# Latent attention over a context followed by a group-routed mixture of experts

A Trainium2 kernel in raw Bass, and a series of changes to it. Each change is traced through the code, then its result is given.

The kernel handles 1024 tokens as eight tiles of 128, with one instruction stream per engine and semaphores ordering the streams. PE projects and scores into eight PSUM banks, ACT exponentiates and copies, and DVE takes maxima, normalises and picks eight of 64 experts per token in a software-pipelined tile loop. Pool then scatters token rows into `xe_table` in DRAM, and once the full `spread` count has arrived SP loads them back, two experts per DMA. PE, ACT and DVE run the experts two at a time in a four-stage pipeline, and Pool adds the results into four `sums` tensors, which DVE finally adds onto `x`. Two `warm` calls on PE multiply `bd` into `bank[0]`, and no instruction uses those products.

## The inputs

The reference program's inputs, by name, type and shape:

~~~text
x: float32 [4, 256, 256]
ctx_512: float32 [4, 64, 64]
L0_xattn_Wq: float32 [2048, 256]
L0_xattn_w_kc_q: float32 [16, 128, 192]
L0_xattn_w_kc_kv: float32 [16, 128, 64]
L0_xattn_W_qr: float32 [16, 192, 64]
L0_xattn_W_kr: float32 [16, 64, 64]
L0_xattn_Wo: float32 [256, 2048]
L0_ffn_router_weight: float32 [64, 256]
L0_ffn_e_bias: float32 [64]
L0_ffn_w_gate: float32 [64, 256, 88]
L0_ffn_w_up: float32 [64, 256, 88]
L0_ffn_w_down: float32 [64, 88, 256]
L0_ffn_sh_gate: float32 [256, 88]
L0_ffn_sh_up: float32 [256, 88]
L0_ffn_sh_down: float32 [88, 256]
~~~

## The kernel

This version passes the check below. Parts that the changes do not touch are left out, as marked.

~~~python
import concourse.bass as bass
from concourse import mybir
from contextlib import ExitStack
P = 128
BATCH, SEQ, DIM = 4, 256, 256
TOK = BATCH * SEQ
TILES = TOK // P
TPB = SEQ // P
KEYS, DC = 64, 64
HEADS, HK, DQ, RK = 16, 128, 192, 64
PAIRS = HEADS // 2
QC = 2
QP = DQ // QC
CH = DIM // P
EXP, GRP, EPG = 64, 8, 8
TOPG, TOPK, FF = 4, 8, 88
CAP = 128
SCALE = 2.5
EPS = 1e-5
OUTS = 4
NSUM = 4
TABLE = [m % 4 if m < 48 else m % 3 if m < 60 else m % 2 for m in range(EXP)]
CLOSING = (3, 2, 0, 1)
BIG = 3.0e38
PICKED = 2048.0
FAR = CAP - PICKED
NOROW = 2.0 * EXP * CAP
ROW = DIM + EXP + 4
C_NUM = DIM + EXP
C_IDENT = 0
C_KEY = C_IDENT + P
C_TOK = C_KEY + EXP
C_COS = C_TOK + TILES
C_SIN = C_COS + DC
C_TRI = C_SIN + DC
C_ALL = C_TRI + P
def program(nc, a, out, dbg):
    f32, f16, u32 = mybir.dt.float32, mybir.dt.float16, mybir.dt.uint32
    ALU, ACT, AX = mybir.AluOpType, mybir.ActivationFunctionType, mybir.AxisListType
    ctx = ExitStack()
    with ctx:
        def sb(name, shape, dt=f32):
            return ctx.enter_context(nc.sbuf_tensor(name, shape, dt))
        def sem(name):
            return ctx.enter_context(nc.semaphore(name))
        xe_table = nc.dram_tensor("xe_table", (EXP * CAP, ROW), f32, kind="Internal").ap()
        sums = [nc.dram_tensor(f"sums{s}", (TOK + CAP, DIM), f32, kind="Internal").ap() for s in range(NSUM)]
# ... lines 48 to 58 left out
        def view(base, off, *dims):
            n = 1
            for d in dims:
                n *= d
            ap = base[:, off:off + n]
            if len(dims) == 2:
                ap = ap.rearrange("p (a b) -> p a b", b=dims[1])
            if len(dims) == 3:
                ap = ap.rearrange("p (a b c) -> p a b c", b=dims[1], c=dims[2])
            if len(dims) == 4:
                ap = ap.rearrange("p (a b c d) -> p a b c d", b=dims[1], c=dims[2], d=dims[3])
            return ap
# ... lines 71 to 85 left out
        WG = EPG * CH * 2 * FF
        WD = EPG * DIM
        WSLOTS = 4
# ... lines 89 to 96 left out
        XS = 3
# ... lines 98 to 102 left out
        YS = 4
        ysb = [view(v_flat, 2560 + s * 512, 2, DIM) for s in range(YS)]
        sg_sh = view(v_flat, 4608, 512)
        SLOT = GRP * ROW
        acc = [view(g_flat, 2 * SLOT, TILES, DIM), view(g_flat, SLOT, TILES, DIM), view(g_flat, 0, TILES, DIM),
               view(v_flat, 5120, TILES, DIM)]
        at = [0]
        def take(*dims):
            n = 1
            for d in dims:
                n *= d
            v = view(small, at[0], *dims)
            at[0] += n
            return v
        rmax, rsum = take(2, HEADS), take(2, HEADS)
        stats, mv = take(TILES, 6), take(TILES, 2)
        veps, lnv, rs0, rs1, rstd = take(TILES), take(TILES), take(TILES), take(TILES), take(TILES)
        ebias = take(EXP)
        el, sc = take(EXP), take(EXP)
        s0 = take(EXP + 1)
        pair = take(GRP, EPG * (EPG - 1) // 2)
        gsum = take(2 * GRP)
        top4 = take(2 * 8)
        msk = take(EXP)
        rep = take(EXP + 1)
        top8, key8 = take(8), take(TOPK)
        wsum = take(TILES)
        mark_sb = take(1)
        key, keys = take(EXP), take(EXP)
        shw = view(region, 25536, 2 * CH, FF)
        shd = view(region, 24064, DIM)
        rw = view(region, 25216, CH, EXP)
        pick16 = region[:, 24320:24576].bitcast(f16).rearrange("p (t e) -> p t e", e=EXP)
        assert at[0] <= 2048
        rows8 = sb("rows8", [P, TILES * TOPK], u32)
        ident = const[:, C_IDENT:C_IDENT + P]
        bank = [ctx.enter_context(nc.psum_tensor(f"bank{i}", [P, 512], f32)) for i in range(8)]
        names = ("ld_const ld_x ld_ctx ld_wqr0 ld_wqr1 ld_wkr ld_wkcq0 ld_wkcq1 ld_wq0 ld_wq1 ld_wkv ld_wo ld_router ld_sh ld_empty "
                 "wkr_zero near_spread filled zeroed ctx_roped bd_zero zero_ok num_ok prep_mm prep_act prep_dve stats1 rstd1 hn1 "
                 "scores nmax expd probs pt pt_sb attn x_ok stats2 rstd2 hn2 "
                 "hn2T hn2T_sb logits elog pick slot_read rows weights spread "
                 "sh_gu sh_act sh_h sh_dn sh_added "
                 "tx xt_ok gu silu h th ht_ok dn y_ok "
                 "added outd d_chain a_chain small_ok").split()
        S = {n: sem(n) for n in names}
        s_w = [sem(f"ld_expert{s}") for s in range(WSLOTS)]
        s_xe = [[sem(f"ld_rows{s}_{pr}") for pr in range(4)] for s in range(XS)]
        s_sum = [sem(f"summed{s}") for s in range(NSUM)]
        s_acc = [[sem(f"ld_sums{s}_{q}") for q in range(OUTS)] for s in range(NSUM)]
        def sums_after(m, s):
            return 16 * TABLE[:max(m, 0)].count(s)
        block = ctx.enter_context(nc.Block())
        TPV = 2 * PAIRS
# ... lines 156 to 159 left out
        NI = len(items)
        NV = NI - 4 - TPV
# ... lines 162 to 164 left out
        def out_by(n):
            a = sum(by_act[:n + 1])
            return a, n + 1 - a
        def move_out(eng, kind, j, n, copy, done):
            b = bank[bank_of[n]]
            if kind == "K":
                eng.wait_ge(S["bd_zero"], 1)
                src = b[:, 0:256].rearrange("p (b k) -> p b k", b=BATCH)
                copy(bd[0:DC, :, 0, :], src[0:DC])
# ... lines 174 to 191 left out
        def _(sp):
            for j in range(2):
# ... lines 194 to 196 left out
                if j == 0:
                    sp.dma_start(ctx_sb[:, :, :], a["ctx"]).then_inc(S["ld_ctx"], 16)
                    sp.dma_start(const[:, :], a["const"]).then_inc(S["ld_const"], 16)
            sp.wait_ge(S["wkr_zero"], 1)
            for h2 in range(2):
                hs = slice(h2 * RK, (h2 + 1) * RK)
                sp.dma_start(wkr[hs, :, h2, :], a["wkr"][hs]).then_inc(S["ld_wkr"], 16)
            for j in range(2):
                hs = slice(8 * j, 8 * j + 8)
# ... lines 206 to 214 left out
            for i in range(EPG):
                sp.dma_start(xe_table[i * GRP * CAP:(i + 1) * GRP * CAP, :].rearrange("(s g) m -> s g m", g=GRP),
                             empty.unsqueeze(1).to_broadcast([P, GRP, ROW])).then_inc(S["filled"], 16)
            sp.wait_ge(S["zero_ok"], 1)
            for s in range(NSUM):
                sp.dma_start(sums[s].rearrange("(t p) m -> p t m", p=P),
                             zeros.unsqueeze(1).to_broadcast([P, TILES + 1, DIM])).then_inc(S["zeroed"], 16)
            def load_weights(n):
                i, pr = n // 4, n % 4
                s, gs = i % WSLOTS, slice(2 * pr, 2 * pr + 2)
                sp.dma_start(wgu_sb[s][:, gs], a["wgu"][i, :, gs]).then_inc(s_w[s], 16)
                sp.dma_start(wdn_sb[s][0:FF, gs], a["wdn"][i, :, gs]).then_inc(s_w[s], 16)
            def load_rows(n):
                i, pr = n // 4, n % 4
                gs = slice(2 * pr, 2 * pr + 2)
                src = xe_table[i * GRP * CAP:(i + 1) * GRP * CAP, :].rearrange("(s g) m -> s g m", g=GRP)
                sp.dma_start(xe[i % XS][:, gs, :], src[:, gs, :]).then_inc(s_xe[i % XS][pr], 16)
            sp.wait_ge(S["prep_mm"], NI)
            sp.dma_start(shd[0:FF, :], a["shd"]).then_inc(S["ld_sh"], 16)
            for n in range(3 * 4):
                load_weights(n)
            sp.wait_ge(S["attn"], TILES)
            for n in range(3 * 4, 4 * 4):
                load_weights(n)
            sp.wait_ge(S["spread"], 16 * TILES * TOPK)
            for n in range(4 * XS):
                load_rows(n)
            LAG = 3
            for n in range(EXP // 2):
# ... lines 244 to 247 left out
                if m >= 0 and m + 4 * XS < EXP // 2:
                    for s in range(NSUM):
                        sp.wait_ge(s_sum[s], sums_after(2 * m + 2, s))
                    load_rows(m + 4 * XS)
            for s in CLOSING:
                for r in range(NSUM) if s != CLOSING[0] else ():
                    sp.wait_ge(s_sum[r], sums_after(EXP - EPG, r))
                sp.wait_ge(s_sum[s], sums_after(EXP, s))
                for q in range(OUTS):
                    ts = slice(q * TILES // OUTS, (q + 1) * TILES // OUTS)
                    sp.dma_start(acc[s][:, ts, :],
                                 sums[s][0:TOK, :].rearrange("(t p) m -> p t m", p=P)[:, ts, :]).then_inc(s_acc[s][q], 16)
            for q in range(OUTS):
                ts = slice(q * TILES // OUTS, (q + 1) * TILES // OUTS)
                sp.wait_ge(S["added"], (NSUM - 1) * OUTS + q + 1)
                sp.dma_start(out.rearrange("(t p) m -> p t m", p=P)[:, ts, :], x[:, ts, :]).then_inc(S["outd"], 16)
            sp.wait_ge(S["outd"], 16 * OUTS)
        @block.tensor
        def _(pe):
            mm, tr = nc.tensor.matmul, nc.tensor.transpose
            def settle(n):
                act, dve = out_by(n)
                pe.wait_ge(S["prep_act"], act)
                if dve:
                    pe.wait_ge(S["prep_dve"], dve)
            def scores(t):
                if t >= 2:
                    pe.wait_ge(S["expd"], t - 1)
                for half in range(2):
                    if t == 0:
                        settle(NV - 5 if half == 0 else NV - 1)
                    for c in range(CH):
                        last = mm(bank[2 * (t % 2) + half][:, :], hnT[:, c, t * P:(t + 1) * P],
                                  g_sb[:, c, t // TPB, 4 * half:4 * half + 4, :].rearrange("p a b -> p (a b)"),
                                  start=(c == 0), stop=(c == CH - 1))
                last.then_inc(S["scores"], 1)
            def warm(count):
                for w in range(count):
                    mm(bank[0][:, :], bd[:, 0].rearrange("p h k -> p (h k)"),
                       bd[:, :, :, :].rearrange("p b h k -> p (b h k)"), start=True, stop=True)
            pe.wait_ge(S["bd_zero"], 1)
            warm(3)
            seen = set()
            for n, (kind, j) in enumerate(items):
                b = bank[bank_of[n]]
                if n == NV:
                    scores(0)
                if n == NV + 8:
                    scores(1)
                if n >= 8:
                    settle(n - 8 if n < NV else max(n - 4, NV - 1))
                first = kind not in seen
                seen.add(kind)
                if kind == "K":
                    pe.wait_ge(S["ctx_roped"], 1)
                    pe.wait_ge(S["ld_const"], 16)
                    for c in range(2):
# ... lines 305 to 339 left out
                if kind == "H":
                    pe.wait_ge(S["hn1"], 2 * j + 2)
                    for q in range(2):
                        for c in range(CH):
# ... lines 344 to 350 left out
                if kind == "V":
                    p, bp = j // 2, j % 2
                    for q in range(2):
                        last = mm(b[:, q * DIM:(q + 1) * DIM],
                                  bd[:, 2 * bp + q, :, :].rearrange("p h k -> p (h k)"),
                                  f_sb[:, p, :], start=True, stop=True)
                last.then_inc(S["prep_mm"], 1)
            def turn_probs(t):
                pe.wait_ge(S["probs"], t + 1)
                if t:
                    pe.wait_ge(S["pt_sb"], 2 * t)
                for half in range(2):
                    if t == 0:
                        settle(NI - 4 + half)
                    for q in range(4):
                        p = 4 * half + q
                        last = tr(bank[4 + half][:, q * P:(q + 1) * P], p_sb[:, t % 2, p * P:(p + 1) * P], ident)
                    last.then_inc(S["pt"], 1)
            def attend(t, half):
                if half == 0 and t:
                    pe.wait_ge(S["x_ok"], t)
                if half == 0 and t >= 3:
                    pe.wait_ge(S["slot_read"], t - 2)
                if t == 0:
                    settle(NI - 1)
                pe.wait_ge(S["pt_sb"], 2 * t + 1 + half)
                for p in range(4 * half, 4 * half + 4):
                    last = mm(bank[6][:, 0:DIM], pt_sb[:, t % 2, p, :], v_sb[:, t // TPB, p, :],
                              start=(p == 0), stop=(p == PAIRS - 1))
                return last
            turned, routed = [0], [0]
            def bank7_read():
                if turned[0]:
                    pe.wait_ge(S["hn2T_sb"], turned[0])
                if routed[0]:
                    pe.wait_ge(S["elog"], routed[0])
            def turn_hn2(t):
                pe.wait_ge(S["hn2"], t + 1)
                bank7_read()
                for c in range(CH):
                    last = tr(bank[7][:, c * P:(c + 1) * P], hn[:, t, c * P:(c + 1) * P], ident)
                last.then_inc(S["hn2T"], 1)
                turned[0] = t + 1
            def route_logits(t):
                bank7_read()
                if t == 0:
                    pe.wait_ge(S["ld_router"], 32)
                for c in range(CH):
                    last = mm(bank[7][:, 256:256 + EXP], hnT[:, c, t * P:(t + 1) * P], rw[:, c, :],
                              start=(c == 0), stop=(c == CH - 1))
                last.then_inc(S["logits"], 1)
                routed[0] = t + 1
            def slot_numbers(t):
                pe.wait_ge(S["pick"], t + 1)
                if t >= TILES - 2:
                    pe.wait_ge(S["slot_read"], t)
                    pe.wait_ge(S["x_ok"], TILES)
                o = bank[6][:, 256:256 + EXP]
                last = mm(o, near16[:, :], pick16[:, t, :], start=True, stop=(t == 0))
                for q in range(t):
                    last = mm(o, ones16[:, :], pick16[:, q, :], start=False, stop=(q == t - 1))
                return last
            def shared_gate_up(half):
                if half == 0:
                    pe.wait_ge(S["ld_sh"], 32)
                    pe.wait_ge(S["expd"], TILES)
                pe.wait_ge(S["hn2T_sb"], 4 * half + 4)
                for gu in range(2):
                    for c in range(CH):
                        last = mm(bank[2 * half + gu][0:FF, :], shw[:, gu * CH + c, :],
                                  hnT[:, c, half * 512:(half + 1) * 512], start=(c == 0), stop=(c == CH - 1))
                last.then_inc(S["sh_gu"], 1)
# ... lines 423 to 452 left out
            def turn_rows(n):
                i, pr = n // 4, n % 4
                pe.wait_ge(s_xe[i % XS][pr], 16 * (i // XS + 1))
                if n >= 2:
                    pe.wait_ge(S["xt_ok"], n - 1)
                for q in range(2):
                    for c in range(CH):
                        last = tr(bank[n % 2][:, (q * CH + c) * P:(q * CH + c + 1) * P],
                                  xe[i % XS][:, 2 * pr + q, c * P:(c + 1) * P], ident)
                last.then_inc(S["tx"], 1)
            def gate_up(n):
                i, pr = n // 4, n % 4
                if pr == 0:
                    pe.wait_ge(s_w[i % WSLOTS], 16 * EPG * (i // WSLOTS + 1))
                pe.wait_ge(S["xt_ok"], n + 1)
                if n >= 2:
                    pe.wait_ge(S["h"], n - 1)
                for q in range(2):
                    for c in range(CH):
                        last = mm(bank[2 + n % 2][:, q * 2 * FF:(q + 1) * 2 * FF], xt[n % 2][:, q, c, :],
                                  wgu_sb[i % WSLOTS][:, 2 * pr + q, c, :], start=(c == 0), stop=(c == CH - 1))
                last.then_inc(S["gu"], 1)
            def turn_hidden(n):
                pe.wait_ge(S["h"], n + 1)
                if n >= 2:
                    pe.wait_ge(S["ht_ok"], n - 1)
                for q in range(2):
                    last = tr(bank[4 + n % 2][0:FF, q * CAP:(q + 1) * CAP], hw[n % 2][:, q, :], ident)
                last.then_inc(S["th"], 1)
            def down(n):
                i, pr = n // 4, n % 4
                pe.wait_ge(S["ht_ok"], n + 1)
                if n >= 2:
                    pe.wait_ge(S["y_ok"], n - 1)
                for q in range(2):
                    last = mm(bank[6 + n % 2][:, q * DIM:(q + 1) * DIM], ht[n % 2][0:FF, q, :],
                              wdn_sb[i % WSLOTS][0:FF, 2 * pr + q, :], start=True, stop=True)
                last.then_inc(S["dn"], 1)
            pe.wait_ge(S["sh_added"], TILES // 2)
            pe.wait_ge(S["slot_read"], TILES)
            pe.wait_ge(S["near_spread"], 1)
            warm(7)
            NP = EXP // 2
            for n in range(NP + 3):
                if n < NP:
                    turn_rows(n)
                if 2 <= n < NP + 2:
                    turn_hidden(n - 2)
                if 1 <= n < NP + 1:
                    gate_up(n - 1)
                if n >= 3:
                    down(n - 3)
        @block.scalar
        def _(act):
            A = nc.scalar.activation
            nc.scalar.preload_act_table_set("natural_log_exp_and_others")
            def copy_out(o, i):
                return A(o, i, ACT.Copy)
            def rsqrt_seed(ts, ready, n, done):
                act.wait_ge(ready, n)
                A(lnv[:, ts], veps[:, ts], ACT.Ln, scale=-2.0).then_inc(S["a_chain"], 1)
                act.wait_ge(S["a_chain"], n)
                A(rs0[:, ts], lnv[:, ts], ACT.Exp, scale=-0.5).then_inc(done, 1)
            def exp_scores(t, h0=0, h1=HEADS):
                if h0 == 0:
                    act.wait_ge(S["nmax"], t + 1)
                    if t >= 2:
                        act.wait_ge(S["pt"], 2 * (t - 1))
                for h in range(h0, h1):
                    last = A(p_sb[:, t % 2, h * KEYS:(h + 1) * KEYS],
                             bank[2 * (t % 2) + h // 8][:, h % 8 * KEYS:(h % 8 + 1) * KEYS], ACT.Exp,
                             bias=rmax[:, t % 2, h:h + 1], accum_out=rsum[:, t % 2, h:h + 1])
                if h1 == HEADS:
                    last.then_inc(S["expd"], 1)
            for n, (kind, j) in enumerate(items):
                if n == 11:
                    rsqrt_seed(slice(0, TILES), S["stats1"], 1, S["rstd1"])
                if by_act[n]:
                    act.wait_ge(S["prep_mm"], n + 1)
                    move_out(act, kind, j, n, copy_out, S["prep_act"])
                if n >= NV and by_act[n]:
# ... lines 534 to 537 left out
            for t in range(TILES + 1):
# ... lines 539 to 554 left out
                      ACT.Copy).then_inc(S["hn2T_sb"], 1)
                if t + 2 < TILES:
                    exp_scores(t + 2, 0, 8)
                if t >= 1:
                    act.wait_ge(S["logits"], t)
                    if t >= 2:
                        act.wait_ge(S["pick"], t - 1)
                    A(el, bank[7][:, 256:256 + EXP], ACT.Exp, scale=-1.0).then_inc(S["elog"], 1)
                if t + 2 < TILES:
                    exp_scores(t + 2, 8, 16)
            for half in range(2):
                act.wait_ge(S["sh_gu"], half + 1)
                if half:
                    act.wait_ge(S["sh_h"], half)
                A(sg_sh[0:FF, :], bank[2 * half][0:FF, :], ACT.Silu).then_inc(S["sh_act"], 1)
            def rows_out(n):
                act.wait_ge(S["tx"], n + 1)
                if n >= 2:
                    act.wait_ge(S["gu"], n - 1)
                A(xt[n % 2], bank[n % 2][:, :].rearrange("p (q c s) -> p q c s", q=2, c=CH),
                  ACT.Copy).then_inc(S["xt_ok"], 1)
            def hidden_out(n):
                act.wait_ge(S["th"], n + 1)
                if n >= 2:
                    act.wait_ge(S["dn"], n - 1)
                A(ht[n % 2][0:FF], bank[4 + n % 2][0:FF, 0:2 * CAP].rearrange("p (q s) -> p q s", q=2),
                  ACT.Copy).then_inc(S["ht_ok"], 1)
            def silu(n):
                act.wait_ge(S["gu"], n + 1)
                if n >= 2:
                    act.wait_ge(S["h"], n - 1)
                A(sg[n % 2], bank[2 + n % 2][:, 0:4 * FF].rearrange("p (q u f) -> p q u f", q=2, u=2)[:, :, 0, :],
                  ACT.Silu).then_inc(S["silu"], 1)
            NP = EXP // 2
            for n in range(NP + 2):
                if n < NP:
                    rows_out(n)
                if n >= 2:
                    hidden_out(n - 2)
                if 1 <= n < NP + 1:
                    silu(n - 1)
        @block.vector
        def _(dve):
            V = nc.vector
            n_chain = [0]
            def then(ins):
                n_chain[0] += 1
                ins.then_inc(S["d_chain"], 1)
                dve.wait_ge(S["d_chain"], n_chain[0])
            def mark(ins):
                n_chain[0] += 1
                ins.then_inc(S["d_chain"], 1)
                return n_chain[0]
            def after(value):
                dve.wait_ge(S["d_chain"], value)
            V.memset(bd[:, :, :, :], 0.0).then_inc(S["bd_zero"], 1)
            V.memset(wkr, 0.0).then_inc(S["wkr_zero"], 1)
            V.memset(zeros, 0.0).then_inc(S["zero_ok"], 1)
            V.memset(ones16[:, :], 1.0)
            V.memset(hn[:, :, C_NUM:ROW], 0.0)
            V.memset(top4, BIG)
            V.memset(s0[:, EXP:EXP + 1], 1e-20)
            V.memset(rep[:, EXP:EXP + 1], -BIG)
            then(V.memset(gsum, BIG))
            dve.wait_ge(S["ld_ctx"], 16)
            dve.wait_ge(S["ld_const"], 16)
            V.tensor_copy(near16[:, :], const[:, C_TRI:C_TRI + P])
            V.tensor_copy(hn[:, :, C_NUM].bitcast(u32), const[:, C_TOK:C_TOK + TILES])
            cosv, sinv = const[:, C_COS:C_COS + DC], const[:, C_SIN:C_SIN + DC]
            hd = DC // 2
            for c in range(2):
                V.tensor_tensor(kvt[:, c, 0:hd], ctx_sb[:, c, hd:DC], sinv[:, 0:hd], ALU.mult)
                V.tensor_tensor(kvt[:, c, hd:DC], ctx_sb[:, c, 0:hd], sinv[:, hd:DC], ALU.mult)
                then(V.tensor_tensor(kvr[:, c, 0:DC], ctx_sb[:, c, :], cosv, ALU.mult))
                then(V.tensor_tensor(kvr[:, c, 0:DC], kvr[:, c, 0:DC], kvt[:, c, :], ALU.add))
                last = V.tensor_copy(kvr[:, c, DC:2 * DC], kvr[:, c, 0:DC])
            last.then_inc(S["ctx_roped"], 1)
            def ln_stats(t):
                then(V.bn_stats(stats[:, t, :], x[:, t, :]))
                return V.bn_aggr(mv[:, t, :], stats[:, t, :])
            def refine(ts):
                then(V.tensor_tensor(rs1[:, ts], rs0[:, ts], veps[:, ts], ALU.mult))
                then(V.tensor_tensor(rs1[:, ts], rs1[:, ts], rs0[:, ts], ALU.mult))
                then(V.scalar_tensor_tensor(rstd[:, ts], rs1[:, ts], 1.5, rs0[:, ts], ALU.add, ALU.mult))
            dve.wait_ge(S["ld_x"], 16)
            for t in range(TILES):
                last = ln_stats(t)
            then(last)
            V.tensor_scalar(veps, mv[:, :, 1], EPS, -0.5, ALU.add, ALU.mult).then_inc(S["stats1"], 1)
            dve.wait_ge(S["rstd1"], 1)
            refine(slice(0, TILES))
            for t in range(TILES):
                V.tensor_scalar(hn[:, t, 0:DIM], x[:, t, :], mv[:, t, 0:1], rstd[:, t:t + 1],
                                ALU.subtract, ALU.mult).then_inc(S["hn1"], 1)
            def softmax_max(t, half):
                if half == 0:
                    dve.wait_ge(S["scores"], t + 1)
                    if t >= 2:
                        dve.wait_ge(S["expd"], t - 1)
                last = V.tensor_reduce(rmax[:, t % 2, 8 * half:8 * half + 8],
                                       bank[2 * (t % 2) + half][:, :].rearrange("p (h k) -> p h k", h=8),
                                       AX.X, ALU.max, negate=True)
                if half == 1:
                    last.then_inc(S["nmax"], 1)
            heads = p_sb.rearrange("p b (h k) -> p b h k", h=HEADS)
            for n, (kind, j) in enumerate(items):
                if not by_act[n]:
                    dve.wait_ge(S["prep_mm"], n + 1)
                    move_out(dve, kind, j, n, V.tensor_copy, S["prep_dve"])
                if n == NV:
                    softmax_max(0, 0)
                    softmax_max(0, 1)
                if n == NV + 13:
                    dve.wait_ge(S["expd"], 1)
                    then(V.reciprocal(rsum[:, 0, :], rsum[:, 0, :]))
                    V.tensor_tensor(heads[:, 0], heads[:, 0],
                                    rsum[:, 0, :].unsqueeze(2).to_broadcast([P, HEADS, KEYS]),
                                    ALU.mult).then_inc(S["probs"], 1)
                if n == NV + 8:
                    softmax_max(1, 0)
                    softmax_max(1, 1)
            for t in range(TILES + 3):
                at1 = t - 1 if 1 <= t <= TILES else None
                pk = t - 2 if 2 <= t < TILES + 2 else None
                pl = t - 3 if t >= 3 else None
                nm = t + 1 if t + 1 < TILES else None
                mx = t + 2 if t + 2 < TILES else None
                if t:
                    dve.wait_ge(S["attn"], t)
                if pl is not None:
                    num = bank[6][:, 256:256 + EXP]
                    q = mark(V.scalar_tensor_tensor(key, num, -float(GRP), const[:, C_KEY:C_KEY + EXP],
                                                    ALU.mult, ALU.add))
                if at1 is not None:
                    V.tensor_tensor(x[:, at1, :], x[:, at1, :], bank[6][:, 0:DIM], ALU.add).then_inc(S["x_ok"], 1)
                if pl is not None:
                    after(q)
                    V.scalar_tensor_tensor(keys, num, FAR, key, ALU.is_lt, ALU.mult).then_inc(S["slot_read"], 1)
                if at1 is not None:
                    dve.wait_ge(S["x_ok"], at1 + 1)
                    a1 = mark(V.bn_stats(stats[:, at1, :], x[:, at1, :]))
                if pl is not None:
                    dve.wait_ge(S["slot_read"], pl + 1)
                    q = mark(V.max(key8, keys))
                if at1 is not None:
                    after(a1)
                    a1 = mark(V.bn_aggr(mv[:, at1, :], stats[:, at1, :]))
                if pl is not None:
                    after(q)
                    V.tensor_scalar(rows8[:, pl * TOPK:(pl + 1) * TOPK], key8, -1.0, NOROW, ALU.mult, ALU.add
                                    ).then_inc(S["rows"], 1)
                if at1 is not None:
                    after(a1)
                    V.tensor_scalar(veps[:, at1:at1 + 1], mv[:, at1, 1:2], EPS, -0.5, ALU.add, ALU.mult
                                    ).then_inc(S["stats2"], 1)
                if pk is not None:
                    dve.wait_ge(S["elog"], pk + 1)
                    p = mark(V.tensor_scalar_add(s0[:, 0:EXP], el, 1.0))
                if pk is not None:
                    after(p)
                    p = mark(V.reciprocal(s0[:, 0:EXP], s0[:, 0:EXP]))
# ... lines 716 to 726 left out
                if nm is not None:
                    dve.wait_ge(S["expd"], nm + 1)
                    n = mark(V.reciprocal(rsum[:, nm % 2, :], rsum[:, nm % 2, :]))
                if pk is not None:
                    after(p)
                    p = mark(V.tensor_reduce(gsum[:, 0:GRP], pair, AX.X, ALU.max))
                if nm is not None:
                    after(n)
                    V.tensor_tensor(heads[:, nm % 2], heads[:, nm % 2],
                                    rsum[:, nm % 2, :].unsqueeze(2).to_broadcast([P, HEADS, KEYS]),
                                    ALU.mult).then_inc(S["probs"], 1)
                if at1 is not None:
                    dve.wait_ge(S["rstd2"], at1 + 1)
                    ts = slice(at1, at1 + 1)
                    a1 = mark(V.scalar_tensor_tensor(rs1[:, ts], rs0[:, ts], veps[:, ts], rs0[:, ts],
                                                     ALU.mult, ALU.mult))
                if pk is not None:
                    after(p)
                    p = mark(V.max(top4[:, 0:8], gsum[:, 0:GRP]))
                if at1 is not None:
                    after(a1)
                    a1 = mark(V.scalar_tensor_tensor(rstd[:, ts], rs1[:, ts], 1.5, rs0[:, ts], ALU.add, ALU.mult))
                if pk is not None:
                    after(p)
                    p = mark(V.match_replace(rep[:, 0:2 * GRP], top4.rearrange("p (a b) -> p a b", b=8)[:, :, 0:TOPG],
                                             gsum, -BIG))
                if at1 is not None:
                    after(a1)
                    V.tensor_scalar(hn[:, at1, 0:DIM], x[:, at1, :], mv[:, at1, 0:1], rstd[:, at1:at1 + 1],
                                    ALU.subtract, ALU.mult).then_inc(S["hn2"], 1)
                if pk is not None:
                    after(p)
                    p = mark(V.scalar_tensor_tensor(msk.rearrange("p (g e) -> p g e", g=GRP),
                                                    rep[:, 0:GRP].unsqueeze(2).to_broadcast([P, GRP, EPG]), -BIG, g,
                                                    ALU.is_equal, ALU.mult))
                if mx is not None:
                    softmax_max(mx, 0)
                if pk is not None:
                    after(p)
                    p = mark(V.max(top8, msk))
                if mx is not None:
                    softmax_max(mx, 1)
                if pk is not None:
                    after(p)
                    p = mark(V.match_replace(rep[:, 0:EXP], top8, msk, -BIG))
                if pk is not None:
                    after(p)
                    V.tensor_single_scalar(pick16[:, pk, :], rep[:, 0:EXP], -BIG, ALU.is_equal).then_inc(S["pick"], 1)
                    then(V.scalar_tensor_tensor(s0, rep, -BIG, s0, ALU.is_equal, ALU.mult,
                                                accum_out=wsum[:, pk:pk + 1]))
                    then(V.reciprocal(wsum[:, pk:pk + 1], wsum[:, pk:pk + 1]))
                    V.tensor_scalar(hn[:, pk, DIM:DIM + EXP], s0[:, 0:EXP], wsum[:, pk:pk + 1], SCALE,
                                    ALU.mult, ALU.mult).then_inc(S["weights"], 1)
            for half in range(2):
                dve.wait_ge(S["sh_act"], half + 1)
                V.tensor_tensor(h_sh[0:FF, half * 512:(half + 1) * 512], sg_sh[0:FF, :], bank[2 * half + 1][0:FF, :],
                                ALU.mult).then_inc(S["sh_h"], 1)
            for j in range(TILES // 2):
                dve.wait_ge(S["sh_dn"], j + 1)
                b = bank[(4, 5, 2, 3)[j]]
                V.tensor_tensor(x[:, 2 * j:2 * j + 2, :], x[:, 2 * j:2 * j + 2, :],
                                b[:, :].rearrange("p (t m) -> p t m", t=2), ALU.add).then_inc(S["sh_added"], 1)
            def hidden(n):
                i, pr = n // 4, n % 4
                dve.wait_ge(S["silu"], n + 1)
                if n >= 2:
                    dve.wait_ge(S["th"], n - 1)
                for q in range(2):
                    g = 2 * pr + q
                    last = V.scalar_tensor_tensor(
                        hw[n % 2][:, q, :], sg[n % 2][:, q, :],
                        xe[i % XS][:, g, DIM + GRP * g + i:DIM + GRP * g + i + 1],
                        bank[2 + n % 2][:, (2 * q + 1) * FF:(2 * q + 2) * FF], ALU.mult, ALU.mult)
                last.then_inc(S["h"], 1)
            def y_out(n):
                dve.wait_ge(S["dn"], n + 1)
                for s in range(NSUM):
                    if sums_after(2 * (n - YS + 1), s) > 0:
                        dve.wait_ge(s_sum[s], sums_after(2 * (n - YS + 1), s))
                V.tensor_copy(ysb[n % YS], bank[6 + n % 2][:, :].rearrange("p (q m) -> p q m", q=2)
                              ).then_inc(S["y_ok"], 1)
            def add_sums(k, q):
                s, ts = CLOSING[k], slice(q * TILES // OUTS, (q + 1) * TILES // OUTS)
                dve.wait_ge(s_acc[s][q], 16)
                if k:
                    dve.wait_ge(S["added"], (k - 1) * OUTS + q + 1)
                V.tensor_tensor(x[:, ts, :], x[:, ts, :], acc[s][:, ts, :], ALU.add).then_inc(S["added"], 1)
            NP = EXP // 2
            for n in range(1, NP + 3):
                if n < NP + 1:
                    hidden(n - 1)
                if n >= 3:
                    y_out(n - 3)
                q = n - (NP + 3 - OUTS)
                if q >= 0:
                    add_sums(0, q)
            for k in range(1, NSUM):
                for q in range(OUTS):
                    add_sums(k, q)
        @block.gpsimd
        def _(pool):
            G = nc.gpsimd
            pool.wait_ge(S["filled"], 16 * EPG)
            for t in range(TILES):
                pool.wait_ge(S["rows"], t + 1)
                pool.wait_ge(S["weights"], t + 1)
                for m in range(t * TOPK, (t + 1) * TOPK):
                    if m == TILES * TOPK - 5:
                        G.memset(mark_sb, 0.0).then_inc(S["near_spread"], 1)
                    G.indirect_dma_start(
                        out=xe_table[:, :], out_offset=bass.IndirectOffsetOnAxis(ap=rows8[:, m:m + 1], axis=0),
                        in_=hn[:, t, :], in_offset=None,
                        bounds_check=EXP * CAP - 1, oob_is_err=False).then_inc(S["spread"], 16)
            pool.wait_ge(S["zeroed"], 16 * NSUM)
            for n in range(EXP // 2):
                i, pr = n // 4, n % 4
                pool.wait_ge(S["y_ok"], n + 1)
                for q in range(2):
                    m = 2 * n + q
                    s = TABLE[m]
                    if sums_after(m, s):
                        pool.wait_ge(s_sum[s], sums_after(m, s))
                    G.indirect_dma_start(
                        out=sums[s][:, :],
                        out_offset=bass.IndirectOffsetOnAxis(
                            ap=xe[i % XS][:, 2 * pr + q, C_NUM:C_NUM + 1].bitcast(u32), axis=0),
                        in_=ysb[n % YS][:, q, :], in_offset=None, compute_op=ALU.add).then_inc(s_sum[s], 16)
def constants():
    import numpy as np
    c = np.zeros((P, C_ALL), np.float32)
    c[:, C_IDENT:C_IDENT + P] = np.eye(P)
    e = np.arange(EXP)
    c[:, C_KEY:C_KEY + EXP] = NOROW - ((e % EPG) * GRP * CAP + e // EPG) - GRP * PICKED
    c[:, C_TOK:C_TOK + TILES] = np.arange(P)[:, None] + P * np.arange(TILES)
    inv = (1.0 / np.float32(10000.0) ** (np.arange(0, DC, 2, dtype=np.float32) / np.float32(DC))).astype(np.float32)
    fr = np.arange(KEYS, dtype=np.float32)[:, None] * inv[None, :]
    cos, sin = np.repeat(np.cos(fr), 2, -1), np.repeat(np.sin(fr), 2, -1)
    sin[:, :DC // 2] *= -1.0
    c[:, C_COS:C_COS + DC] = np.tile(cos, (P // KEYS, 1))
    c[:, C_SIN:C_SIN + DC] = np.tile(sin, (P // KEYS, 1))
    c[:, C_TRI:C_TRI + P] = np.triu(np.ones((P, P)), 1) - PICKED * np.eye(P)
    return c
def empty_row():
    import numpy as np
    r = np.zeros((P, ROW), np.float32)
    r[:, C_NUM] = (TOK + np.arange(P)).astype(np.uint32).view(np.float32)
    return r
def kernel(**inputs):
# ... lines 875 to 878 left out
    def pack(w):
        e, r, c = w.shape
        return w.reshape(GRP, EPG, r // P, P, c).transpose(1, 3, 0, 2, 4)
    gate, up = pack(v["ffn_w_gate"]), pack(v["ffn_w_up"])
    d = {
# ... lines 884 to 894 left out
        "ebias": np.tile(v["ffn_e_bias"].reshape(1, EXP), (P, 1)),
# ... lines 896 to 902 left out
    for name, arr in d.items():
        arr = np.ascontiguousarray(arr)
        arrays[f"in_{name}"] = arr
        aps[name] = nc.dram_tensor(f"in_{name}", arr.shape, mybir.dt.float32, kind="ExternalInput").ap()
    out = nc.dram_tensor("out", (TOK, DIM), mybir.dt.float32, kind="ExternalOutput").ap()
# ... lines 908 to 911 left out
~~~

## The check

Each version is built for the chip and then run in the instruction-level simulator with its race detector on. The run must end, and the outputs must be finite and agree with the reference within bounds. A version can fail by a data race (a PSUM bank conflict among them), a semaphore race, a deadlock, NaN or inf, wrong values, a read of memory that it has not written, or a refusal by the build. The simulator fills memory that was never written with NaN and refuses most reads of bytes that still belong to an earlier tile.

## Change 1, to the kernel above

~~~diff
--- before.py
+++ after.py
@@ -18,6 +18,7 @@
 SCALE = 2.5
 EPS = 1e-5
 OUTS = 4
+WARM = 3
 NSUM = 4
 TABLE = [m % 4 if m < 48 else m % 3 if m < 60 else m % 2 for m in range(EXP)]
 CLOSING = (3, 2, 0, 1)
@@ -127,7 +128,6 @@
         rep = take(EXP + 1)
         top8, key8 = take(8), take(TOPK)
         wsum = take(TILES)
-        mark_sb = take(1)
         key, keys = take(EXP), take(EXP)
         shw = view(region, 25536, 2 * CH, FF)
         shd = view(region, 24064, DIM)
@@ -138,7 +138,7 @@
         ident = const[:, C_IDENT:C_IDENT + P]
         bank = [ctx.enter_context(nc.psum_tensor(f"bank{i}", [P, 512], f32)) for i in range(8)]
         names = ("ld_const ld_x ld_ctx ld_wqr0 ld_wqr1 ld_wkr ld_wkcq0 ld_wkcq1 ld_wq0 ld_wq1 ld_wkv ld_wo ld_router ld_sh ld_empty "
-                 "wkr_zero near_spread filled zeroed ctx_roped bd_zero zero_ok num_ok prep_mm prep_act prep_dve stats1 rstd1 hn1 "
+                 "wkr_zero filled zeroed ctx_roped bd_zero zero_ok num_ok prep_mm prep_act prep_dve stats1 rstd1 hn1 "
                  "scores nmax expd probs pt pt_sb attn x_ok stats2 rstd2 hn2 "
                  "hn2T hn2T_sb logits elog pick slot_read rows weights spread "
                  "sh_gu sh_act sh_h sh_dn sh_added "
@@ -286,7 +286,7 @@
                     mm(bank[0][:, :], bd[:, 0].rearrange("p h k -> p (h k)"),
                        bd[:, :, :, :].rearrange("p b h k -> p (b h k)"), start=True, stop=True)
             pe.wait_ge(S["bd_zero"], 1)
-            warm(3)
+            warm(WARM)
             seen = set()
             for n, (kind, j) in enumerate(items):
                 b = bank[bank_of[n]]
@@ -490,8 +490,8 @@
                 last.then_inc(S["dn"], 1)
             pe.wait_ge(S["sh_added"], TILES // 2)
             pe.wait_ge(S["slot_read"], TILES)
-            pe.wait_ge(S["near_spread"], 1)
-            warm(7)
+            pe.wait_ge(S["spread"], 16 * (TILES * TOPK - 6))
+            warm(6)
             NP = EXP // 2
             for n in range(NP + 3):
                 if n < NP:
@@ -831,8 +831,6 @@
                 pool.wait_ge(S["rows"], t + 1)
                 pool.wait_ge(S["weights"], t + 1)
                 for m in range(t * TOPK, (t + 1) * TOPK):
-                    if m == TILES * TOPK - 5:
-                        G.memset(mark_sb, 0.0).then_inc(S["near_spread"], 1)
                     G.indirect_dma_start(
                         out=xe_table[:, :], out_offset=bass.IndirectOffsetOnAxis(ap=rows8[:, m:m + 1], axis=0),
                         in_=hn[:, t, :], in_offset=None,
~~~

The change drops the Pool memset of `mark_sb` and its semaphore `near_spread`, makes the PE wait for `spread` at `16 * (TILES * TOPK - 6)`, runs six warm matmuls there, and names a constant `WARM`. Two things are to be checked: whether that partial count of `spread` is well defined with several scatters in flight, and whether `key` and `keys` remain sound after `mark_sb` leaves `small`.

Pool issues 64 row scatters, `m` from 0 to `TILES * TOPK - 1`, each with `.then_inc(S["spread"], 16)`. Before a tile's eight it waits for `rows` and `weights`; nothing in that loop waits for an earlier scatter, so scatters of several tiles can be in flight together. The Trainium skill's page on DMA states that a transfer's SDMA engines finish independently and that an intermediate count does not tell what has landed.

The new wait asks for 16 * 58 = 928 out of 1024. Increments worth six scatters are missing then, and they can come from any scatters still in flight, so no fixed set of increments meets it. SP's wait for `16 * TILES * TOPK` takes the whole sum and leaves no choice. PE's wait is a semaphore race. A chip would not be harmed: the wait only times `warm(6)`, and `turn_rows` waits on `s_xe` itself.

`take` counts columns upward. Without `mark_sb`, `key` moves from column 835 to 834 and `keys` from 899 to 898; they stay disjoint and below 2048. That place holds.

Verdict: it fails with a semaphore race.

Result: the version failed with a semaphore race.

~~~text
SemaphoreRace: PE (I-938) waits for semaphore $147 spread >= 928, which can be met by Pool (I-3174) (incremented it to 16), Pool (I-3177) (incremented it to 32), Pool (I-3180) (incremented it to 48), Pool (I-3183) (incremented it to 64), Pool (I-3186) (incremented it to 80), Pool (I-3189) (incremented it to 96), Pool (I-3192) (incremented it to 112), Pool (I-3195) (incremented it to 128), Pool (I-3200) (incremented it to 144), Pool (I-3203) (incremented it to 160), Pool (I-3206) (incremented it to 176), Pool (I-3209) (incremented it to 192), Pool (I-3212) (incremented it to 208), Pool (I-3215) (incremented it to 224), Pool (I-3218) (incremented it to 240), Pool (I-3221) (incremented it to 256), Pool (I-3226) (incremented it to 272), Pool (I-3229) (incremented it to 288), Pool (I-3232) (incremented it to 304), Pool (I-3235) (incremented it to 320), Pool (I-3238) (incremented it to 336), Pool (I-3241) (incremented it to 352), Pool (I-3244) (incremented it to 368), Pool (I-3247) (incremented it to 384), Pool (I-3252) (incremented it to 400), Pool (I-3255) (incremented it to 416), Pool (I-3258) (incremented it to 432), Pool (I-3261) (incremented it to 448), Pool (I-3264) (incremented it to 464), Pool (I-3267) (incremented it to 480), Pool (I-3270) (incremented it to 496), Pool (I-327 [cut]
~~~

## Change 2, to the kernel above

~~~diff
--- before.py
+++ after.py
@@ -491,7 +491,7 @@
             pe.wait_ge(S["sh_added"], TILES // 2)
             pe.wait_ge(S["slot_read"], TILES)
             pe.wait_ge(S["near_spread"], 1)
-            warm(7)
+            warm(10)
             NP = EXP // 2
             for n in range(NP + 3):
                 if n < NP:
@@ -561,7 +561,7 @@
                         act.wait_ge(S["pick"], t - 1)
                     A(el, bank[7][:, 256:256 + EXP], ACT.Exp, scale=-1.0).then_inc(S["elog"], 1)
                 if t + 2 < TILES:
-                    exp_scores(t + 2, 8, 16)
+                    exp_scores(t + 2, 12, 16)
             for half in range(2):
                 act.wait_ge(S["sh_gu"], half + 1)
                 if half:
@@ -607,8 +607,8 @@
                 return n_chain[0]
             def after(value):
                 dve.wait_ge(S["d_chain"], value)
+            V.memset(wkr, 0.0).then_inc(S["wkr_zero"], 1)
             V.memset(bd[:, :, :, :], 0.0).then_inc(S["bd_zero"], 1)
-            V.memset(wkr, 0.0).then_inc(S["wkr_zero"], 1)
             V.memset(zeros, 0.0).then_inc(S["zero_ok"], 1)
             V.memset(ones16[:, :], 1.0)
             V.memset(hn[:, :, C_NUM:ROW], 0.0)
@@ -656,7 +656,6 @@
                                        AX.X, ALU.max, negate=True)
                 if half == 1:
                     last.then_inc(S["nmax"], 1)
-            heads = p_sb.rearrange("p b (h k) -> p b h k", h=HEADS)
             for n, (kind, j) in enumerate(items):
                 if not by_act[n]:
                     dve.wait_ge(S["prep_mm"], n + 1)
@@ -664,15 +663,14 @@
                 if n == NV:
                     softmax_max(0, 0)
                     softmax_max(0, 1)
-                if n == NV + 13:
-                    dve.wait_ge(S["expd"], 1)
-                    then(V.reciprocal(rsum[:, 0, :], rsum[:, 0, :]))
-                    V.tensor_tensor(heads[:, 0], heads[:, 0],
-                                    rsum[:, 0, :].unsqueeze(2).to_broadcast([P, HEADS, KEYS]),
-                                    ALU.mult).then_inc(S["probs"], 1)
-                if n == NV + 8:
+                if n == NV + 4:
                     softmax_max(1, 0)
                     softmax_max(1, 1)
+            heads = p_sb.rearrange("p b (h k) -> p b h k", h=HEADS)
+            dve.wait_ge(S["expd"], 1)
+            then(V.reciprocal(rsum[:, 0, :], rsum[:, 0, :]))
+            V.tensor_tensor(heads[:, 0], heads[:, 0], rsum[:, 0, :].unsqueeze(2).to_broadcast([P, HEADS, KEYS]),
+                            ALU.mult).then_inc(S["probs"], 1)
             for t in range(TILES + 3):
                 at1 = t - 1 if 1 <= t <= TILES else None
                 pk = t - 2 if 2 <= t < TILES + 2 else None
@@ -690,6 +688,9 @@
                 if pl is not None:
                     after(q)
                     V.scalar_tensor_tensor(keys, num, FAR, key, ALU.is_lt, ALU.mult).then_inc(S["slot_read"], 1)
+                if pk is not None:
+                    dve.wait_ge(S["elog"], pk + 1)
+                    p = mark(V.tensor_scalar_add(s0[:, 0:EXP], el, 1.0))
                 if at1 is not None:
                     dve.wait_ge(S["x_ok"], at1 + 1)
                     a1 = mark(V.bn_stats(stats[:, at1, :], x[:, at1, :]))
@@ -831,7 +832,7 @@
                 pool.wait_ge(S["rows"], t + 1)
                 pool.wait_ge(S["weights"], t + 1)
                 for m in range(t * TOPK, (t + 1) * TOPK):
-                    if m == TILES * TOPK - 5:
+                    if m == TILES * TOPK - 6:
                         G.memset(mark_sb, 0.0).then_inc(S["near_spread"], 1)
                     G.indirect_dma_start(
                         out=xe_table[:, :], out_offset=bass.IndirectOffsetOnAxis(ap=rows8[:, m:m + 1], axis=0),
~~~

The change starts the second `exp_scores` call at head 12, moves `softmax_max(1, ...)` and the first `probs` step, adds an earlier `tensor_scalar_add` into `s0`, swaps two memsets, and adjusts `warm` and the mark. Two things are to be checked: whether the PE reaches `scores(1)` without needing later DVE copies, and whether every head of `p_sb` and `rsum` is written for each tile.

PE issues `scores(1)` at `n == NV + 8`, ahead of that item's own `settle`. The item before it, `NV + 7`, calls `settle(max(n - 4, NV - 1))`, which needs copies through `NV + 3`. DVE meets the moved `softmax_max(1, 0)` at `NV + 4`, after its own copies through that item, so PE needs no DVE copy that stands behind the wait for `scores` at 2. This place holds.

For tiles 2 to 7, ACT calls `exp_scores(t + 2, 0, 8)` and then `exp_scores(t + 2, 12, 16)`. Heads 8 to 11 are skipped, while `h1 == HEADS` still increments `expd`, so every wait is met.

At tile 2, `p_sb[:, 0]` and `rsum[:, 0, :]` keep tile 0's entries for those heads. DVE had turned `rsum` into its reciprocal and scaled `heads[:, 0]` in place. It now inverts `rsum` again, back to the sum, and multiplies: tile 0's exponentials return unnormalised. `turn_probs` transposes all eight pairs, `attend` sums them, and `x` receives wrong attention.

Verdict: it gives wrong values.

Result: the version gave wrong values.

~~~text
output 0 (4, 256, 256): relative error 2.808e+00 (under 2e-2 is asked for); farthest at (1, 138, 95): -39.30458068847656 for -0.7563033699989319
~~~

## Change 3, to the kernel above

~~~diff
--- before.py
+++ after.py
@@ -18,6 +18,7 @@
 SCALE = 2.5
 EPS = 1e-5
 OUTS = 4
+WARM = 3
 NSUM = 4
 TABLE = [m % 4 if m < 48 else m % 3 if m < 60 else m % 2 for m in range(EXP)]
 CLOSING = (3, 2, 0, 1)
@@ -127,7 +128,6 @@
         rep = take(EXP + 1)
         top8, key8 = take(8), take(TOPK)
         wsum = take(TILES)
-        mark_sb = take(1)
         key, keys = take(EXP), take(EXP)
         shw = view(region, 25536, 2 * CH, FF)
         shd = view(region, 24064, DIM)
@@ -138,7 +138,7 @@
         ident = const[:, C_IDENT:C_IDENT + P]
         bank = [ctx.enter_context(nc.psum_tensor(f"bank{i}", [P, 512], f32)) for i in range(8)]
         names = ("ld_const ld_x ld_ctx ld_wqr0 ld_wqr1 ld_wkr ld_wkcq0 ld_wkcq1 ld_wq0 ld_wq1 ld_wkv ld_wo ld_router ld_sh ld_empty "
-                 "wkr_zero near_spread filled zeroed ctx_roped bd_zero zero_ok num_ok prep_mm prep_act prep_dve stats1 rstd1 hn1 "
+                 "wkr_zero filled zeroed ctx_roped bd_zero zero_ok num_ok prep_mm prep_act prep_dve stats1 rstd1 hn1 "
                  "scores nmax expd probs pt pt_sb attn x_ok stats2 rstd2 hn2 "
                  "hn2T hn2T_sb logits elog pick slot_read rows weights spread "
                  "sh_gu sh_act sh_h sh_dn sh_added "
@@ -286,7 +286,7 @@
                     mm(bank[0][:, :], bd[:, 0].rearrange("p h k -> p (h k)"),
                        bd[:, :, :, :].rearrange("p b h k -> p (b h k)"), start=True, stop=True)
             pe.wait_ge(S["bd_zero"], 1)
-            warm(3)
+            warm(WARM)
             seen = set()
             for n, (kind, j) in enumerate(items):
                 b = bank[bank_of[n]]
@@ -490,8 +490,8 @@
                 last.then_inc(S["dn"], 1)
             pe.wait_ge(S["sh_added"], TILES // 2)
             pe.wait_ge(S["slot_read"], TILES)
-            pe.wait_ge(S["near_spread"], 1)
-            warm(7)
+            pe.wait_ge(S["spread"], 16 * (TILES * TOPK - 8))
+            warm(8)
             NP = EXP // 2
             for n in range(NP + 3):
                 if n < NP:
@@ -831,8 +831,6 @@
                 pool.wait_ge(S["rows"], t + 1)
                 pool.wait_ge(S["weights"], t + 1)
                 for m in range(t * TOPK, (t + 1) * TOPK):
-                    if m == TILES * TOPK - 5:
-                        G.memset(mark_sb, 0.0).then_inc(S["near_spread"], 1)
                     G.indirect_dma_start(
                         out=xe_table[:, :], out_offset=bass.IndirectOffsetOnAxis(ap=rows8[:, m:m + 1], axis=0),
                         in_=hn[:, t, :], in_offset=None,
~~~

The change removes `mark_sb` and `near_spread`, makes the PE wait for `spread` at `16 * (TILES * TOPK - 8)`, runs eight warm matmuls there, and names a constant `WARM`. Two things are to be checked: whether all earlier readers of `bank[0]` have finished before those matmuls, and whether that count of `spread` is well defined while Pool may have further scatters in flight.

`bank[0]` receives scores of even tiles, read by DVE in `softmax_max` and by ACT in `exp_scores`. `shared_gate_up(0)` overwrites it after waiting for `expd` at `TILES`, and each tile's `exp_scores` waits for `nmax` first, so both kinds of read are over by then. Its next reader is ACT's first `ACT.Silu`, which increments `sh_act`. DVE waits for `sh_act` before `sh_h` and raises `sh_added` after that, and PE waits for `sh_added` at 4 before `warm(8)`. The bank is free.

`spread` gains 16 from each of 64 scatters, 1024 in all. The wait asks for 16 * 56 = 896, as many as tiles 0 to 6 issue. Pool, however, starts the last tile's eight on `rows` and `weights` at 8, without waiting for a scatter to land. The Trainium skill's DMA page has each engine of a transfer add its increment independently, so increments of the last eight can stand in for missing earlier ones.

Which scatters meet 896 is undefined: a semaphore race. On a chip the start of `warm(8)` would vary but no result, since `turn_rows` waits on `s_xe`.

Verdict: it fails with a semaphore race.

Result: the version failed with a semaphore race.

~~~text
SemaphoreRace: PE (I-938) waits for semaphore $147 spread >= 896, which can be met by Pool (I-3176) (incremented it to 16), Pool (I-3179) (incremented it to 32), Pool (I-3182) (incremented it to 48), Pool (I-3185) (incremented it to 64), Pool (I-3188) (incremented it to 80), Pool (I-3191) (incremented it to 96), Pool (I-3194) (incremented it to 112), Pool (I-3197) (incremented it to 128), Pool (I-3202) (incremented it to 144), Pool (I-3205) (incremented it to 160), Pool (I-3208) (incremented it to 176), Pool (I-3211) (incremented it to 192), Pool (I-3214) (incremented it to 208), Pool (I-3217) (incremented it to 224), Pool (I-3220) (incremented it to 240), Pool (I-3223) (incremented it to 256), Pool (I-3228) (incremented it to 272), Pool (I-3231) (incremented it to 288), Pool (I-3234) (incremented it to 304), Pool (I-3237) (incremented it to 320), Pool (I-3240) (incremented it to 336), Pool (I-3243) (incremented it to 352), Pool (I-3246) (incremented it to 368), Pool (I-3249) (incremented it to 384), Pool (I-3254) (incremented it to 400), Pool (I-3257) (incremented it to 416), Pool (I-3260) (incremented it to 432), Pool (I-3263) (incremented it to 448), Pool (I-3266) (incremented it to 464), Pool (I-3269) (incremented it to 480), Pool (I-3272) (incremented it to 496), Pool (I-327 [cut]
~~~

## Change 4, to the kernel above

~~~diff
--- before.py
+++ after.py
@@ -491,7 +491,7 @@
             pe.wait_ge(S["sh_added"], TILES // 2)
             pe.wait_ge(S["slot_read"], TILES)
             pe.wait_ge(S["near_spread"], 1)
-            warm(7)
+            warm(10)
             NP = EXP // 2
             for n in range(NP + 3):
                 if n < NP:
@@ -831,7 +831,7 @@
                 pool.wait_ge(S["rows"], t + 1)
                 pool.wait_ge(S["weights"], t + 1)
                 for m in range(t * TOPK, (t + 1) * TOPK):
-                    if m == TILES * TOPK - 5:
+                    if m == TILES * TOPK - 6:
                         G.memset(mark_sb, 0.0).then_inc(S["near_spread"], 1)
                     G.indirect_dma_start(
                         out=xe_table[:, :], out_offset=bass.IndirectOffsetOnAxis(ap=rows8[:, m:m + 1], axis=0),
~~~

The change raises the second `warm` call from seven to ten matmuls and moves the Pool memset that increments `near_spread` one scatter earlier. Two things are to be checked: whether the condition `m == TILES * TOPK - 6` is met exactly once so that `near_spread` reaches 1, and whether `bank[0]` is free of readers when the added matmuls write it.

`TILES * TOPK - 6` is 58. The loops give `m` each value from 0 to 63 once, and 58 falls to `t` = 7, whose range is 56 to 63. The memset of `mark_sb` therefore runs once, between the second and third scatter of that tile, and raises `near_spread` to 1. Pool reaches it on `rows` and `weights` at 8. DVE issues both increments inside its tile loop, ahead of the `sh_added` increments that PE has already waited for, so nothing behind PE's wait is needed to meet it.

The ten matmuls write `bank[0]`. Its scores were read by `softmax_max` and `exp_scores`, and `shared_gate_up(0)` waited for `expd` at 8 before overwriting them. ACT's `Silu` read of the bank increments `sh_act`; DVE waits for that before it raises `sh_added`, and PE waits for `sh_added` at 4. The other shared readers use banks 1 to 5. The next reader, `rows_out(0)`, waits for `tx`, which `turn_rows(0)` raises behind the ten matmuls on PE. No reader overlaps them.

Verdict: it passes the check.

Result: the version passed the check.
